# A change to a kernel

A Trainium2 kernel in raw Bass. Each change is traced through the code before it is run; then its result is given, and at the end why.

## The inputs

From the reference program:

~~~python
kernel_name = 'mk_audio_tower_d1_tok_audfeat768_r4_405c2b'
~~~

The reference program's inputs, by name, type and shape:

~~~text
x: float32 [4, 1024, 192]
L0_tok_w_dw: float32 [192, 1, 7]
L0_tok_b_dw: float32 [192]
L0_tok_w_pw: float32 [192, 192, 1]
L0_tok_b_pw: float32 [192]
L0_tok_gamma: float32 [192]
L0_tok_beta: float32 [192]
L0_attn_Wq: float32 [192, 192]
L0_attn_Wk: float32 [192, 192]
L0_attn_Wv: float32 [192, 192]
L0_attn_Wo: float32 [192, 192]
L0_ffn_Wg: float32 [192, 8]
L0_ffn_bg: float32 [8]
L0_ffn_W1: float32 [8, 192, 768]
L0_ffn_b1: float32 [8, 768]
L0_ffn_W2: float32 [8, 768, 192]
L0_ffn_b2: float32 [8, 192]
L0_ffn_Wv: float32 [192]
L0_ffn_bv: float32 []
L0_ffn_Wm: float32 [192]
L0_ffn_bm: float32 []
L0_ffn_Wo: float32 [2, 192]
L0_ffn_bo: float32 [192]
L0_ffn_bk_scale: float32 []
~~~

## The kernel

This version passes the check below. Parts that the changes do not touch are left out, as marked.

~~~python
from contextlib import ExitStack
import concourse.bass as bass
from concourse import mybir
P = 128
F32 = mybir.dt.float32
I32 = mybir.dt.int32
BF16 = mybir.dt.bfloat16
ALU = mybir.AluOpType
ACT = mybir.ActivationFunctionType
AX = mybir.AxisListType.X
B, S, D = 4, 1024, 192
DC = D // 2
DL = D - 128
TAPS = 7
HALO = TAPS // 2
N = S // 2
NT = N // P
TT = B * NT
NC = D // 2 + 1
NS = D // 2 - 1
NF = NT // 2
QT = N // 4
HEADS, HD = 12, 16
QUAD = 32
HG = HEADS // 4
HR = HD + 1
HC4 = 4 * HR
PARTS = 3
Q_PART = ((0,), (1,), (2,), (0, 1))
K_PART = ((0, 1), (0, 1), (0, 1), (2,))
FOUR = len(Q_PART)
STACK_LOADS = 2 * FOUR
PAIRS = HEADS // 2
def pair_units(j, g):
    return [(j, tuple(range(4 * g + 2 * i, 4 * g + 2 * i + 2))) for i in range(2)]
GROUPS = [pair_units(0, g) for g in range(HG)]
for g in range(HG):
    GROUPS += [[(j, tuple(range(4 * g, 4 * g + 4)))] for j in (3, 2)] + [pair_units(1, g)]
UNITS = [unit for group in GROUPS for unit in group]
NU = len(UNITS)
LAST_OF_HEADS = [max(n for n, (j, heads) in enumerate(UNITS) if heads[0] // 4 == g) for g in range(HG)]
E, HID = 8, 768
HC = HID // P
UPS = HC // 2
SLOT_TILES = TT + E - 1
EARLY = TT - NT
SURE = -(-(EARLY * P - E * (P - 1)) // P)
PASSES = (slice(0, EARLY), slice(EARLY, TT))
KEEP = int(N * (1.0 - 0.6))
LCH = 32
CH = N // LCH
GR = 4
SL = LCH // GR
LEVELS = CH.bit_length() - 1
GROUP_SCALE = 2.0 ** -7
EPS_LN = 1e-5
EPS_ATTN = 2e-12
V_MAX, CLAMP = 3.0, 10.0
MAGIC = float(0x5F3759DF)
RSQRT_ROUNDS = 3
class Steps:
    def __init__(self, eng, sem):
        self.eng, self.sem, self.count = eng, sem, 0
    def mark(self, ins):
        ins.then_inc(self.sem, 1)
        self.count += 1
        return ins
    def settle(self, but=0):
        self.eng.wait_ge(self.sem, self.count - but)
    def then(self, ins):
        self.mark(ins)
        self.settle()
def ahead(eng, sem, value):
    if not (isinstance(value, int) and value <= 0):
        eng.wait_ge(sem, value)
def build(nc, t):
    with ExitStack() as ctx:
        def sb(name, shape, dt=F32):
            return ctx.enter_context(nc.sbuf_tensor(name, shape, dt))
        def sem(name):
            return ctx.enter_context(nc.semaphore(name))
        ring = [ctx.enter_context(nc.psum_tensor(f"ring{i}", [P, 2, 512], F32)) for i in range(2)]
        att_all = ctx.enter_context(nc.psum_tensor("att", [P, HG, 512], F32))
        att = [att_all[:, i, :] for i in range(HG)]
        misc = ctx.enter_context(nc.psum_tensor("misc", [P, 512], F32))
        def squares(u):
            j, heads = UNITS[u]
            return (prob if len(heads) == 2 else prob4)[:, u % 4, :, 0:N - P * j]
        def turn_bank(b):
            return ring[b % 2] if b < B - 1 else att_all[:, 0:2, :]
        def slots_bank(i, slot):
            return ring[1][:, slot, :] if isinstance(i, int) and i < 2 else att[slot]
        ring4 = [r[:, :, :].rearrange("p a (b n) -> p (a b) n", b=2) for r in ring]
        wdw = sb("wdw", [P, 2, TAPS])
        vec2 = sb("vec2", [P, 2, 2])
        wpw = sb("wpw", [P, 2, D])
        dft_c = sb("dft_c", [P, 2, D])
        gamma = sb("gamma", [P, D])
        beta = sb("beta", [P, D])
# ... lines 100 to 129 left out
        def of_parity(ap, h):
            return ap.rearrange("p (n four) -> p n four", four=4)[:, :, 2 * h:2 * h + 2]
        def in_pairs(ap):
            return ap.rearrange("p (n two) -> p n two", two=2)
        def rows_of(h):
            return slice(DL * h, DL * h + DL)
        w1b_area = sb("w1b", [P, E * HID])
# ... lines 137 to 145 left out
        conv = wide[:, 0:S].rearrange("p (h n) -> p h n", h=2)
# ... lines 147 to 155 left out
        HALF = N // 2
        PACKED = N + HALF
        def long_tokens(ap, h):
            return ap[:, HALF * h:HALF * h + HALF]
        def short_tokens(ap, h):
            return ap[DL * h:DL * h + DL, N:PACKED]
# ... lines 162 to 164 left out
        def parts_in(area, first):
            return [area[:, first + i * HALF:first + (i + 1) * HALF].bitcast(BF16) for i in range(PARTS)]
        assert 2 * PARTS * HALF <= 2 * HID
        q_parts, k_parts, s_parts = parts_in(q_area, 0), parts_in(k_area, 0), parts_in(q_area, PARTS * HALF)
# ... lines 169 to 183 left out
        h_all = sb("h_all", [P, TT, D])
        x2_all = sb("x2_all", [P, TT, D])
        stats = sb("stats", [P, NT, 6])
        mv = sb("mv", [P, NT, 2])
        nx = sb("nx", [P, NT])
        ny = sb("ny", [P, NT])
# ... lines 190 to 264 left out
        def dram(name, shape, dt=F32):
            return nc.dram_tensor(name, shape, dt, kind="Internal").ap()
        part_dram = [dram(f"{n}_parts", (PARTS, HD, HEADS, N), BF16) for n in "qk"]
# ... lines 268 to 278 left out
        s_wa = sem("attention_weights_loaded")
# ... lines 280 to 292 left out
        q1_ready, q2_ready, q3_ready = sem("q_part1"), sem("q_part2"), sem("q_part3")
        k1_ready, k2_ready, k3_ready = sem("k_part1"), sem("k_part2"), sem("k_part3")
        q_rest, k_rest, s_rest = sem("q_rest"), sem("k_rest"), sem("short_rest")
        s1_ready, s2_ready, s3_ready = sem("short_part1"), sem("short_part2"), sem("short_part3")
        s_part_out = [sem("q_parts_stored"), sem("k_parts_stored")]
        s_stack = sem("stacks_loaded")
# ... lines 299 to 301 left out
        v_copied = sem("v_copied")
# ... lines 303 to 317 left out
        t2_done, t2_copied = sem("x2_transposed"), sem("x2T_copied")
        lg_done = sem("logits_done")
# ... lines 320 to 348 left out
        CONV = [(wdw, "w_dw"), (vec2, "vec2"), (ident, "ident")]
        FRONT = [(wpw, "w_pw"), (dft_c, "dft_c"), (cos_n, "cos_n"), (sin_n, "sin_n")]
        ATTN = [(gamma, "gamma"), (beta, "beta"), (wq, "wq"), (wk, "wk"), (wv, "wv"),
                (wo, "wo"), (pick, "pick"), (sel, "sel"), (pref, "pref"), (steps, "steps"), (ones, "ones")]
        MOE = [(tri_strict, "tri_strict"), (rev, "rev"), (thr, "thr"), (tidx, "tidx"), (wgm, "wgm"),
               (wvrow, "wvrow"), (bvcol, "bvcol"), (onecol, "onecol"), (scale3, "scale3"), (token_row, "token_row"),
               (lane_tab, "lane_tab"), (dump_tab, "dump_tab"),
               (b1t, "b1t")]
        TILE_PAIRS = (SLOT_TILES - 1) // 2
        LAST_PAIR = TILE_PAIRS - 1
        assert SLOT_TILES % 2 == 1
        IN_DRAM = SLOT_TILES - 2
        assert SURE == 5 and SURE % 2 == 1
        TAPS_EARLY = 5
        WARM_START, WARM_CONV, WARM_FOLD = 26, 26, 20
        WARM_PROJECT, WARM_EXPERTS, WARM_FEATURES, WARM_ROWS = 56, 32, 14, 10
        def order(front, project, attend):
            front(0)
            project(0)
            front(1)
            attend(0)
            project(1)
            for b in range(1, B):
                if b + 1 < B:
                    front(b + 1)
                attend(b)
                if b + 1 < B:
                    project(b + 1)
        def load_rows(eng, dst, dram_, parts):
            if len(parts) == 1:
                src = dram_[parts[0]].rearrange("d h n -> d (h n)")[:, None, :].to_broadcast([HD, 2, HEADS * N])
            else:
                src = dram_[0:2].rearrange("i d h n -> d i (h n)")
            eng.dma_start(dst.rearrange("p h n -> p (h n)"), src).then_inc(s_stack, 16)
        def store_parts(eng, b, h, parts, ready):
            if b > 0:
                eng.wait_ge(s_stack, 16 * STACK_LOADS * b)
            for i in range(PARTS):
                rows = part_dram[h][i].rearrange("d h n -> (d h) n")
                eng.wait_ge(ready[i], b + 1)
                eng.dma_start(rows[0:P, :], parts[i]).then_inc(s_part_out[h], 16)
                eng.wait_ge((s1_ready, s2_ready, s3_ready)[i], b + 1)
                eng.dma_start(rows[P:D, :], s_parts[i][rows_of(h), :]).then_inc(s_part_out[h], 16)
        def store_out(eng, odd):
            for i in range(2):
                for b in range(odd, B, 2):
                    eng.wait_ge(out_ready, B * i + b + 1)
                    first = NT * b + 2 * i
                    eng.dma_start(t["out"][P * first:P * first + 2 * P, :].rearrange("(n p) d -> p n d", p=P),
                                  h_all[:, first:first + 2, :]).then_inc(s_out, 16)
        @block.sync
        def _(sp):
            def load(dst, name, s):
                sp.dma_start(dst if isinstance(dst, bass.AP) else dst[:], t[name]).then_inc(s, 16)
            def load_x(b):
                if b > 0:
                    sp.wait_ge(tap_sums_done, min(b, 2))
                    sp.wait_ge(conv_done, 2 * b)
                sp.dma_start(xin[:, 0, HALO:HALO + S], t["x"][b, 0:P, :]).then_inc(s_x, 16)
                for h in range(2):
                    first = HALO - 2 * h
                    sp.dma_start(xin[rows_of(h), 1, first:first + S], t["x"][b, P:D, :]).then_inc(s_x, 16)
            load_x(0)
            for dst, name in FRONT:
                load(dst, name, s_wf)
            for dst, name in ATTN:
                load(dst, name, s_wa)
            load_x(1)
            def front(b):
                if 0 < b < B - 1:
                    sp.wait_ge(s_stack, 16 * STACK_LOADS * b)
                    load_x(b + 1)
            def project(b):
                store_parts(sp, b, 0, q_parts, (q1_ready, q2_ready, q3_ready))
                sp.wait_ge(s_part_out[0], 16 * 2 * PARTS * (b + 1))
                if b > 0:
                    sp.wait_ge(s_done, NU * b)
                for j, parts in enumerate(Q_PART):
                    load_rows(sp, q_stack[j::FOUR, :, :], part_dram[0], parts)
            def save_x2(b):
                sp.wait_ge(x2_ready, b + 1)
                rows = x2_dram[N * b:N * b + N, :].rearrange("(n p) d -> p n d", p=P)
                tiles = slice(NT * b, NT * b + NT)
                sp.dma_start(rows[:, :, 0:D], x2_all[:, tiles, :]).then_inc(s_saved, 16)
                sp.dma_start(rows[:, :, D:2 * P], x2_all[:, tiles, P:D]).then_inc(s_saved, 16)
            def attend(b):
                if b > 0:
                    save_x2(b - 1)
# ... lines 437 to 444 left out
            sp.wait_ge(conv_done, 2 * B)
            sp.wait_ge(s_stack, 16 * STACK_LOADS * B)
            sp.dma_start(w2[:], t["w2"]).then_inc(s_w2, 16)
            sp.wait_ge(s_done, NU * B)
# ... lines 449 to 483 left out
        def _(pool):
            minus_one = pool.to_reg(-1.0)
            nc.gpsimd.memset(idle[:], 0.0).then_inc(idle_zeroed, 1)
            nc.gpsimd.memset(xin[:, :, 0:HALO - 2], 0.0).then_inc(pool_step, 1)
            nc.gpsimd.memset(xin[:, 0, HALO - 2:HALO], 0.0).then_inc(pool_step, 1)
            nc.gpsimd.memset(xin[:, :, HALO + S:], 0.0).then_inc(zeroed, 1)
            nc.gpsimd.memset(va[:], 0.0).then_inc(pool_step, 1)
            pool.wait_ge(pool_step, 3)
            nc.gpsimd.memset(va[:, :, :, HD:HD + 1], 1.0).then_inc(zeroed, 1)
            def front(b):
                pass
            def project(b):
                store_parts(pool, b, 1, k_parts, (k1_ready, k2_ready, k3_ready))
            def attend(b):
                if b == B - 1:
                    pool.wait_ge(v_done, B)
                    nc.gpsimd.memset(xnT[DC:DC + 1, 1, :], 1.0).then_inc(ones_rows, 1)
                    pool.wait_ge(q3_ready, B)
                    pool.wait_ge(k3_ready, B)
                    pool.wait_ge(k2_ready, B)
                    nc.gpsimd.memset(x2T[DC:DC + 1, 1, :], 1.0).then_inc(ones_rows, 1)
                for n in range(NU):
                    pool.wait_ge(sq_done, NU * b + n + 1)
                    diag = squares(n)[:, :, 0:P]
                    nc.gpsimd.affine_select(diag, diag, [[0, len(UNITS[n][1])], [1, P]], ALU.is_ge, minus_one,
                                            base=0, channel_multiplier=-1).then_inc(p_ready, 1)
            order(front, project, attend)
            def gather(i, slot):
                if i == 0:
                    pool.wait_ge(s_saved, 32 * (B - 1))
                    pool.wait_ge(slots_named, 1)
                    pool.wait_ge(back_done, 2 * B)
                if i == SURE:
                    pool.wait_ge(s_saved, 32 * B)
                    pool.wait_ge(slots_named, 2)
                ahead(pool, xst_done, i - 1)
                known = x2_dram[0:N * (B - 1 if i < SURE else B), :]
                nc.gpsimd.indirect_dma_start(xs[slot], None, known,
                                             bass.IndirectOffsetOnAxis(source_i[:, i:i + 1], 0)).then_inc(s_xs[slot], 16)
            def store_slots(i, slot):
                if i == IN_DRAM:
                    pool.wait_ge(s_lane, 16)
                if i == SURE:
                    pool.wait_ge(slots_named, 2)
                pool.wait_ge(vc_ready, i + 1)
                nc.gpsimd.indirect_dma_start(ffn_dram, bass.IndirectOffsetOnAxis(target_i[:, i:i + 1], 0),
                                             ys[slot], None).then_inc(s_ys[slot], 16)
            for i in range(SURE):
                gather(i, i % 2)
            pool.wait_ge(s_vzero, 16)
            for i in range(SLOT_TILES):
                store_slots(i, i % 2)
# ... lines 536 to 538 left out
        def _(act):
            def front(b):
                act.wait_ge(col_done, 2 * b + 1)
                if b > 0:
                    act.wait_ge(row_done, b)
                else:
                    act.wait_ge(gh_zeroed, 1)
                nc.scalar.activation(gh[0:1, 0, D:D + NC], ring[1][0:1, 1, 0:NC], ACT.Copy).then_inc(gh_copied, 1)
                act.wait_ge(col_done, 2 * b + 2)
                nc.scalar.activation(gh[:, :, 0:D], ring[0][:, :, 0:D], ACT.Copy).then_inc(gh_copied, 1)
                if b > 0:
                    prefixes(b - 1)
                act.wait_ge(row_done, b + 1)
                if b > 0:
                    act.wait_ge(xn_ready, b)
                    act.wait_ge(xt_done, 2 * b)
                nc.scalar.activation(y[:, 0:2, 0:NC], ring4[1][:, 0:2, NS:D], ACT.Copy).then_inc(a_copied, 1)
                nc.scalar.activation(xn[:, 0:2, 0:NS], ring4[1][:, 0:2, 0:NS], ACT.Copy).then_inc(a_copied, 1)
            def attend(b):
                if b == B - 1:
                    for done in range(B - 1):
                        turned(done)
                if b == 0:
                    act.wait_ge(s_wa, 16 * len(ATTN))
                for n in range(NU):
                    j, heads = UNITS[n]
                    act.wait_ge(s_done, NU * b + n + 1)
                    if n == 0 and b > 0:
                        act.wait_ge(wo_done, b)
                    if n >= 4 or b > 0:
                        act.wait_ge(av_done, NU * b + n - 3)
                    bank = (ring if len(heads) == 2 else ring4)[n % 2]
                    nc.scalar.activation(squares(n), bank[:, :, 0:N - P * j], ACT.Square,
                                         bias=ones[:, 0:1], scale=0.25).then_inc(sq_done, 1)
                    if b == B - 1 and n == 3:
                        exponents(0)
            def sums(b):
                for g in range(HG):
                    act.wait_ge(av_done, NU * b + LAST_OF_HEADS[g] + 1)
                    if g == 0 and b > 0:
                        act.wait_ge(tok_done, 2 * b)
                    nc.scalar.activation(oT[:, g, :], att[g], ACT.Copy).then_inc(ot_copied, 1)
            def turned_back(b):
                act.wait_ge(back_done, 2 * b + 2)
                nc.scalar.activation(att_T, ring_packed[0], ACT.Copy).then_inc(back_copied, 1)
            def project(b):
                if b == 0:
                    copy_taps(1)
                if b > 0:
                    act.wait_ge(v_done, b)
                for c in range(2):
                    act.wait_ge(xt_done, 2 * b + c + 1)
                    nc.scalar.activation((xn_long, xn_short)[c], ring[0][:, c, :], ACT.Copy).then_inc(xt_copied, 1)
                if b > 0:
                    sums(b - 1)
                for source, total, into, ready, freed in (
                        (q_done, q_sum, q_parts, q1_ready, s_part_out[0]), (q_done, k_sum, k_parts, k1_ready, s_part_out[1]),
                        (k_done, s_sum, s_parts, s1_ready, s_part_out[1])):
                    act.wait_ge(source, b + 1)
                    if b > 0:
                        act.wait_ge(freed, 16 * 2 * PARTS * b)
                    nc.scalar.activation(into[0], total, ACT.Copy).then_inc(ready, 1)
                for left, into, left_ready, ready in ((q_left, q_parts, q_rest, q2_ready), (k_left, k_parts, k_rest, k2_ready),
                                                      (s_left, s_parts, s_rest, s2_ready)):
                    act.wait_ge(left_ready, b + 1)
                    nc.scalar.activation(into[1], left, ACT.Copy).then_inc(ready, 1)
                act.wait_ge(v_done, b + 1)
                if b == 0:
                    act.wait_ge(zeroed, 2)
                else:
                    act.wait_ge(av_done, NU * b)
                nc.scalar.activation(va[:, :, :, 0:HD],
                                     ring4[1][:, :, 0:D].rearrange("p t (h d) -> p t h d", d=HD),
                                     ACT.Copy).then_inc(v_copied, 1)
                if b > 0:
                    turned_back(b - 1)
                    act.wait_ge(s_done, NU * b)
                act.wait_ge(s_part_out[1], 16 * 2 * PARTS * (b + 1))
                for j, parts in enumerate(K_PART):
                    load_rows(act, k_stack[j::FOUR, :, :], part_dram[1], parts)
                if b == B - 1:
                    prefixes(b)
            def prefixes(b):
                act.wait_ge(pre_done, b + 1)
                nc.scalar.activation(pref[0:NT, :], misc[0:NT, 2 * P:2 * P + HG * HC4], ACT.Copy
                                     ).then_inc(pre_copied, 1)
# ... lines 625 to 629 left out
            def copy_taps(n):
                act.wait_ge(tap_sums_done, n + 1)
                nc.scalar.activation(conv_s, att[n], ACT.Identity, bias=vec2[:, 0, 1:2]).then_inc(tap_sums_copied, 1)
            copy_taps(0)
            def exponents(n):
                act.wait_ge(nd_ready, n + 1)
                nc.scalar.activation(ex[:, PASSES[n], :], ex[:, PASSES[n], :], ACT.Exp).then_inc(ex_ready, 1)
            def turned(b):
                act.wait_ge(t2_done, b + 1)
                if b == 0:
                    act.wait_ge(k3_ready, B)
                if b >= 2:
                    act.wait_ge(lg_done, b - 1)
                nc.scalar.activation((xnT, x2T)[b % 2][0:DC, :, :], turn_bank(b)[0:DC, :, :],
                                     ACT.Copy).then_inc(t2_copied, 1)
# ... lines 645 to 648 left out
            def copy_slots(i, slot):
                act.wait_ge(xst_done, i + 1)
                ahead(act, up_done, i - 1)
                nc.scalar.activation(xsT[slot][:], slots_bank(i, slot)[:, 0:2 * P].rearrange("p (c n) -> p c n", c=2),
                                     ACT.Copy).then_inc(xst_copied, 1)
            def gelu(i, slot):
                act.wait_ge(w1_fetched, 3 * i + 3)
                act.wait_ge(up_done, i + 1)
                ahead(act, dn_done, i - 1)
                for c in range(HC):
                    nc.scalar.activation(hT[slot][:, c, :], ring[slot][:, c % 2, P * (c // 2):P * (c // 2) + P],
                                         ACT.Gelu_apprx_tanh, bias=b1_col[slot][:, c:c + 1]
                                         ).then_inc(gelu_done, 1)
            def pair(i, last=False):
                gelu(2 * i + 1, 1)
                copy_slots(2 * i + 2, 0)
                gelu(2 * i + 2, 0)
                if not last:
                    copy_slots(2 * i + 3, 1)
# ... lines 668 to 682 left out
        def _(dve):
            st = Steps(dve, dve_step)
            def convolve(b, halves=(0, 1), some=range(TAPS)):
                dve.wait_ge(s_x, 48 * (b + 1))
                if b == 0:
                    dve.wait_ge(s_wc, 16 * len(CONV))
                if b > 0:
                    dve.wait_ge(pw_done, 2 * b)
# ... lines 691 to 699 left out
                        if tap == 0:
                            ins = nc.vector.tensor_scalar(dst, src, w, vec2[:, 0, c:c + 1], ALU.mult, ALU.add)
                        else:
                            st.settle(but=len(chains) - 1)
                            ins = nc.vector.scalar_tensor_tensor(dst, src, w, dst, ALU.mult, ALU.add)
                        st.mark(ins)
                if TAPS - 1 in some:
                    st.settle()
                    nc.vector.tensor_scalar(nz[:, 0:1], nz[:, 0:1], 1.0, None, ALU.mult).then_inc(conv_done, len(halves))
            def layernorm(src, dst):
                for i in range(NT):
                    st.mark(nc.vector.bn_stats(stats[:, i, :], src(i)))
                st.settle()
                for i in range(NT):
                    st.mark(nc.vector.bn_aggr(mv[:, i, :], stats[:, i, :]))
                st.settle()
                st.then(nc.vector.tensor_scalar(nx[:], mv[:, :, 1], EPS_LN, None, ALU.add))
                st.then(nc.vector.tensor_scalar(ny[:].bitcast(I32), nx[:].bitcast(I32), -0.5, MAGIC,
                                                ALU.mult, ALU.add))
                for _ in range(RSQRT_ROUNDS):
                    st.then(nc.vector.tensor_tensor(nz[:], ny[:], ny[:], ALU.mult))
                    st.then(nc.vector.scalar_tensor_tensor(nz[:], nz[:], -0.5, nx[:], ALU.mult, ALU.mult))
                    st.then(nc.vector.scalar_tensor_tensor(ny[:], nz[:], 1.5, ny[:], ALU.add, ALU.mult))
                for i in range(NT):
                    st.mark(nc.vector.tensor_scalar(dst(i), src(i), mv[:, i, 0:1], ny[:, i:i + 1],
                                                    ALU.subtract, ALU.mult))
                st.settle()
            def pool(b):
                V = nc.vector
                even_n = N // 2
                def gather(into, bank, c):
                    st.then(V.tensor_reduce(into, bank, AX, ALU.max))
                    st.then(V.tensor_scalar(into, into, vec2[:, 1, c:c + 1], 0.0, ALU.add, ALU.max))
                def fold(of, low, high, h):
                    near, far = of[:, 0:P], of[:, even_n - h:even_n - h - P:-1]
                    V.tensor_tensor(low, near, far, ALU.add).then_inc(pool_done, 1)
                    V.tensor_tensor(high[:, 1 - h:], near[:, 1 - h:], far[:, 1 - h:], ALU.subtract).then_inc(pool_done, 1)
                dve.wait_ge(pw_done, 2 * b + 1)
                if b > 0:
# ... lines 739 to 746 left out
            def untangle(b):
                dve.wait_ge(row_done, b + 1)
                if b > 0:
                    dve.wait_ge(xt_done, 2 * b)
                st.mark(nc.vector.tensor_copy(y[:, 2:4, 0:NC], ring4[1][:, 2:4, NS:D]))
                nc.vector.tensor_copy(xn[:, 2:4, 0:NS], ring4[1][:, 2:4, 0:NS]).then_inc(y_done, 1)
                st.settle()
                dve.wait_ge(y_done, b + 1)
                dve.wait_ge(a_copied, 2 * (b + 1))
                sine = xn[:, :, 0:NS]
                st.then(nc.vector.tensor_tensor(y[:, :, D - 1:NC - 1:-1], y[:, :, 1:NC - 1], sine, ALU.add))
                st.then(nc.vector.tensor_tensor(y[:, :, 1:NC - 1], y[:, :, 1:NC - 1], sine, ALU.subtract))
            def normalise(b):
                layernorm(lambda i: y[:, i, :], lambda i: y[:, i, :])
                if b == 0:
                    dve.wait_ge(s_wa, 16 * len(ATTN))
                else:
                    dve.wait_ge(xt_done, 2 * b)
                hb = h_all[:, NT * b:NT * b + NT, :]
                g3 = gamma[:, None, :].to_broadcast([P, NT, D])
                b3 = beta[:, None, :].to_broadcast([P, NT, D])
                st.then(nc.vector.tensor_tensor(hb, y[:], g3, ALU.mult))
                st.then(nc.vector.tensor_tensor(hb, hb, b3, ALU.add))
                layernorm(lambda i: h_all[:, NT * b + i, :], lambda i: xn[:, i, :])
                nc.vector.tensor_copy(nz[:, 0:1], xn[:, 0, 0:1]).then_inc(xn_ready, 1)
            def front(b):
                pool(b)
                if b == 0:
                    convolve(1, (0,))
                if b >= 2:
                    add_attended(b - 2)
                    normalise_again(b - 2)
                untangle(b)
                normalise(b)
                if b == 0:
                    convolve(1, (1,))
                elif b < B - 1:
                    convolve(b + 1, (0,))
            def project(b):
                if 0 < b < B - 1:
                    convolve(b + 1, (1,), range(TAPS_EARLY))
                for total, into, left, ready, left_ready in ((q_sum, q_parts, q_left, q1_ready, q_rest),
                                                             (k_sum, k_parts, k_left, k1_ready, k_rest),
                                                             (s_sum, s_parts, s_left, s1_ready, s_rest)):
                    if left_ready is s_rest and b > 0:
                        dve.wait_ge(av_done, NU * b)
                    dve.wait_ge(ready, b + 1)
                    nc.vector.tensor_tensor(left, total, into[0], ALU.subtract).then_inc(left_ready, 1)
                for into, left, ready, left_ready, last_ready in ((q_parts, q_left, q2_ready, q_rest, q3_ready),
                                                                  (k_parts, k_left, k2_ready, k_rest, k3_ready),
                                                                  (s_parts, s_left, s2_ready, s_rest, s3_ready)):
                    dve.wait_ge(left_ready, b + 1)
                    dve.wait_ge(ready, b + 1)
                    nc.vector.tensor_tensor(into[2], left, into[1], ALU.subtract).then_inc(last_ready, 1)
                dve.wait_ge(s3_ready, b + 1)
                if b > 0:
                    divide(b - 1)
                    if b < B - 1:
                        convolve(b + 1, (1,), range(TAPS_EARLY, TAPS))
                if b == B - 1:
                    add_attended(b - 1)
                    normalise_again(b - 1)
            def attend(b):
                if b == B - 1:
                    choose(0)
                    place(0)
                    name_tiles(0)
                    name_slots(0)
            def normalise_again(b):
                layernorm(lambda i: h_all[:, NT * b + i, :], lambda i: x2_all[:, NT * b + i, 0:D])
                nc.vector.tensor_copy(nz[:, 0:1], x2_all[:, NT * b, 0:1]).then_inc(x2_ready, 1)
            def divide(b):
                for a in range(2):
                    dve.wait_ge(tok_done, 2 * b + a + 1)
                    st.then(nc.vector.reciprocal(rden[:, a, :], by_token[:, a, :, HD]))
                    nc.vector.tensor_tensor(attended[:, a, :, :], by_token[:, a, :, 0:HD],
                                            rden[:, a, :, None].to_broadcast([P, 2 * HEADS, HD]), ALU.mult
                                            ).then_inc(o_ready, 1)
            def add_attended(b):
                dve.wait_ge(wo_done, b + 1)
                hb = h_all[:, NT * b:NT * b + NT, :].rearrange("p (a i) d -> p a i d", a=2)
                st.then(nc.vector.tensor_tensor(hb, hb, projected, ALU.add))
                nc.vector.tensor_copy(nz[:, 0:1], h_all[:, NT * b, 0:1]).then_inc(attn_added, 1)
            V = nc.vector
# ... lines 831 to 974 left out
            def fetch_w1(i, slot, bias=True):
                e = dve.value_load(te_i[0:1, bass.ds(i, 1)], min_val=0, max_val=E - 1)
                ahead(dve, up_done, i - 1)
                V.tensor_copy(w1_wide[slot], w1a[:, bass.ds(e * HID, HID)]).then_inc(w1_fetched, 1)
                V.tensor_copy(w1_pair[slot], w1b[:, bass.ds(e * (HID // 2), HID // 2)]).then_inc(w1_fetched, 1)
                if bias:
                    fetch_bias(i, slot, e)
            def fetch_bias(i, slot, e):
                ahead(dve, gelu_done, HC * (i - 1))
                V.tensor_copy(b1_col[slot], b1t[:, bass.ds(e * HC, HC)]).then_inc(w1_fetched, 1)
            def count_higher(i):
                b = i // NT
                if i > 1:
                    st.settle(but=1)
                st.mark(V.tensor_scalar((junk, junk2)[i % 2], wide[:, N * b:N * b + N], score[:, i:i + 1], None,
                                        ALU.is_gt, ALU.add, accum_out=pos[:, i:i + 1]))
# ... lines 991 to 1087 left out
            def times(dst, later, earlier):
                st.then(V.tensor_tensor(gp[:], later[:, :, None, :].to_broadcast([P, 4, 4, 4]),
                                        earlier.rearrange("p k j -> p j k")[:, None, :, :]
                                        .to_broadcast([P, 4, 4, 4]), ALU.mult))
                return V.tensor_reduce(dst, gp[:], AX, ALU.add)
# ... lines 1093 to 1174 left out
        def _(pe):
            def keep_clock(n, bank=att[2]):
                for _ in range(n):
                    nc.tensor.matmul(bank[:, 0:2 * P], idle[:, 0:P], idle[:], start=True, stop=True)
            def pointwise(b):
                if b > 0:
                    pe.wait_ge(gh_copied, 2 * b)
                    pe.wait_ge(y_done, b)
                    pe.wait_ge(a_copied, 2 * b)
                    pe.wait_ge(v_copied, b)
                for h in range(2):
                    pe.wait_ge(conv_done, 2 * b + 1 + h)
                    nc.tensor.matmul(ring[1][rows_of(h), 0, :], wpw[:, 0, P:D], conv[:, h, :], start=True, stop=False)
                if b > 0:
                    pe.wait_ge(s_rest, b)
                    ahead(pe, back_copied, b - 1)
                for h in range(2):
                    nc.tensor.matmul(ring[0][:, h, :], wpw[:, 0, 0:P], conv[:, h, :], start=True, stop=False)
                if b < 2:
                    pe.wait_ge(tap_sums_copied, b + 1)
                for h in range(2):
                    last = nc.tensor.matmul(ring[0][:, h, :], wpw[rows_of(h), 1, 0:P], conv_s[rows_of(h), :],
                                            start=False, stop=True)
                last.then_inc(pw_done, 1)
                for h in range(2):
                    last = nc.tensor.matmul(ring[1][rows_of(h), 0, :], wpw[rows_of(h), 1, P:D], conv_s[rows_of(h), :],
                                            start=False, stop=True)
                last.then_inc(pw_done, 1)
            def transform(b):
                middle = ring[1][:, 1, 0:NC]
                parts = ((even, even_s, slice(0, NC)), (odd, odd_s, slice(NC, D)))
                pe.wait_ge(pool_done, 8 * b + 4)
                for i in range(NF):
                    for src, _, dst in parts:
# ... lines 1209 to 1231 left out
                last.then_inc(row_done, 1)
            def turn_channels(src, wait, done):
                for i in range(NT):
                    wait(i)
                    h, k = divmod(i, 2)
                    last = nc.tensor.transpose(long_tokens(ring_packed[0], h)[:, P * k:P * k + P], src[:, i, 0:P], ident[:])
                last.then_inc(done, 1)
                for k in range(2):
                    for h in range(2):
                        last = nc.tensor.matmul(short_tokens(ring_packed[0], h)[:, P * k:P * k + P],
                                                src[:, 2 * h + k, P:D], ident[:], start=True, stop=True)
                last.then_inc(done, 1)
            def by_tokens(out, src, w):
                for i in range(NT):
                    h, k = divmod(i, 2)
                    nc.tensor.matmul(out[i], long_tokens(src, h)[:, P * k:P * k + P], w[:, 0, :], start=(k == 0), stop=False)
                for k in range(2):
                    for h in range(2):
                        last = nc.tensor.matmul(out[2 * h + k], short_tokens(src, h)[:, P * k:P * k + P],
                                                w[DL * h:DL * h + DL, 1, :], start=False, stop=(k == 1))
                return last
            def project(b):
                pe.wait_ge(xn_ready, b + 1)
                if b > 0:
                    pe.wait_ge(sq_done, NU * b)
                for c in range(2):
                    for i in range(NT):
                        if c == 0:
                            last = nc.tensor.transpose(ring[0][:, 0, P * i:P * i + P], xn[:, i, 0:P], ident[:])
                        else:
                            for h in range(2):
                                last = nc.tensor.matmul(ring[0][rows_of(h), 1, P * i:P * i + P], xn[:, i, P:D], ident[:],
                                                        start=True, stop=True)
                    last.then_inc(xt_done, 1)
                if b == 0:
                    keep_clock(10, misc)
                pe.wait_ge(xt_copied, 2 * b + 1)
                nc.tensor.matmul(q_sum, wq[:, 0, 0:P], xn_long, start=True, stop=False)
                pe.wait_ge(xt_copied, 2 * b + 2)
                nc.tensor.matmul(k_sum, wk[:, 0, 0:P], xn_long, start=True, stop=False)
                for h, w in enumerate((wq, wk)):
                    nc.tensor.matmul(s_sum[rows_of(h), :], w[:, 0, P:D], xn_long, start=True, stop=False)
                for h, (total, w) in enumerate(((q_sum, wq), (k_sum, wk))):
                    last = nc.tensor.matmul(total, w[rows_of(h), 1, 0:P], xn_short[rows_of(h), :], start=False, stop=True)
                last.then_inc(q_done, 1)
                for h, w in enumerate((wq, wk)):
                    last = nc.tensor.matmul(s_sum[rows_of(h), :], w[rows_of(h), 1, P:D], xn_short[rows_of(h), :],
                                            start=False, stop=True)
                last.then_inc(k_done, 1)
                if b > 0:
                    turn_attended(b - 1)
                pe.wait_ge(q_rest, b + 1)
                for i in range(NT):
                    nc.tensor.matmul(ring4[1][:, i, 0:D], xn_long[:, P * i:P * i + P], wv[:, 0, :], start=(i % 2 == 0), stop=False)
                for k in range(2):
                    for h in range(2):
                        i = 2 * h + k
                        last = nc.tensor.matmul(ring4[1][:, i, 0:D], xn_short[rows_of(h), P * i:P * i + P],
                                                wv[rows_of(h), 1, :], start=False, stop=(k == 1))
                last.then_inc(v_done, 1)
                if b > 0:
                    pe.wait_ge(s_rest, b + 1)
                    turn_back(b - 1)
                else:
                    keep_clock(8, misc)
                if b == B - 1:
                    prefixes(b)
                    output(b - 1)
            def prefixes(b):
                pe.wait_ge(v_copied, b + 1)
                for j in range(NT):
                    last = nc.tensor.matmul(misc[0:NT, 2 * P:2 * P + HG * HC4], steps[:, j, :],
                                            va[:, j, :, 0:HR], start=(j == 0), stop=(j == NT - 1))
                last.then_inc(pre_done, 1)
# ... lines 1306 to 1317 left out
            def turn_back(b):
                turn_channels(att_tok, lambda i: pe.wait_ge(o_ready, 2 * b + i // 2 + 1), back_done)
            def output(b):
                pe.wait_ge(back_copied, b + 1)
                by_tokens([projected[:, i // 2, i % 2, :] for i in range(NT)], att_T, wo).then_inc(wo_done, 1)
            def attend(b):
                pe.wait_ge(s_stack, 16 * STACK_LOADS * (b + 1))
                def scores(n):
                    j, heads = UNITS[n]
                    bank = (ring if len(heads) == 2 else ring4)[n % 2]
                    if n == 1 and b < B - 1:
                        pe.wait_ge(y_done, b + 2)
                        pe.wait_ge(a_copied, 2 * (b + 2))
                    if n >= 2:
                        pe.wait_ge(sq_done, NU * b + n - 1)
                    for at, h in enumerate(heads):
                        last = nc.tensor.matmul(bank[:, at, 0:N - P * j],
                                                k_stack[:, h, P * j:P * j + P], q_stack[:, h, P * j:N],
                                                start=True, stop=True)
                    last.then_inc(s_done, 1)
                def values(n):
                    j, heads = UNITS[n]
                    if n == 0 and b > 0:
                        pe.wait_ge(attn_added, b)
                    pe.wait_ge(p_ready, NU * b + n + 1)
                    for at, h in enumerate(heads):
                        g, q = divmod(h, 4)
                        last = nc.tensor.matmul(att[g][QUAD * q:QUAD * q + QUAD, P * j:N],
                                                va[:, j, h, :], squares(n)[:, at, :],
                                                start=(j == 0), stop=(j == 1))
                    last.then_inc(av_done, 1)
                first = [sum(len(group) for group in GROUPS[:i]) for i in range(len(GROUPS) + 1)]
                for n in range(NU + 2):
                    if n < NU:
                        scores(n)
                    if b == B - 1 and n == 0:
                        count(0)
                    for i in range(len(GROUPS)):
                        if first[i + 1] - 1 == n - 2:
                            for u in range(first[i], first[i + 1]):
                                values(u)
            def turn(b):
                pe.wait_ge(x2_ready, b + 1)
                if b >= 2:
                    pe.wait_ge(t2_copied, b - 1)
                for c in range(2):
                    for i in range(NT):
                        last = nc.tensor.transpose(turn_bank(b)[0:DC, c, P * i:P * i + P],
                                                   x2_all[:, NT * b + i, DC * c:DC * c + DC], ident[:])
                last.then_inc(t2_done, 1)
            def count(n):
                pe.wait_ge(oh_ready, n + 1)
                chosen = oh[:, PASSES[n], :].rearrange("p t e -> p (t e)")
                w = chosen.shape[1]
                nc.tensor.matmul(misc[:, 2 * P:2 * P + w], tri_strict[:], chosen, start=True, stop=True)
                nc.tensor.matmul(misc[:, 3 * P:3 * P + w], ones[:], chosen, start=True, stop=True).then_inc(cnt_done, 1)
            def find_tokens(n):
                pe.wait_ge(pos_ready, n + 1)
                for i in range(PASSES[n].start, PASSES[n].stop):
                    last = nc.tensor.matmul(misc[:, 2 * P:2 * P + 2 * SLOT_TILES], lane_hot[:, i, :],
                                            by_slot[:, i, :, :].rearrange("p k i -> p (k i)"),
                                            start=(i == PASSES[n].start), stop=(i == PASSES[n].stop - 1))
                last.then_inc(slots_found, 1)
            def logits(b):
                for i in range(NT):
                    at = 16 * (NT * b + i)
                    for c in range(2):
                        last = nc.tensor.matmul(misc[:, at:at + E + 1],
                                                (xnT, x2T)[b % 2][0:DC + c, c, P * i:P * i + P],
                                                wgm[0:DC + c, c, :], start=(c == 0), stop=(c == 1))
                last.then_inc(lg_done, 1)
            def sum_taps(b):
                for tap in range(TAPS):
                    last = nc.tensor.matmul(att[b], taps[:, tap, :], of_parity(xin[:, 1, tap:tap + S], 0),
                                            start=(tap == 0), stop=(tap == TAPS - 1))
                last.then_inc(tap_sums_done, 1)
# ... lines 1394 to 1400 left out
            keep_clock(WARM_CONV)
            pe.wait_ge(s_wf, 16 * len(FRONT))
            pointwise(0)
            keep_clock(WARM_FOLD)
# ... lines 1405 to 1408 left out
            keep_clock(WARM_PROJECT)
            pe.wait_ge(s_wa, 16 * len(ATTN))
            project(0)
            pointwise(1)
# ... lines 1413 to 1416 left out
            for b in range(1, B):
                if b + 1 < B:
                    pointwise(b + 1)
                    output(b - 1)
                    transform(b + 1)
                if b + 1 == B:
                    pe.wait_ge(s_wm, 16 * len(MOE))
                    pe.wait_ge(ones_rows, 2)
                    turn(0)
                    turn(1)
                    for done in range(b):
                        if done == b - 1:
                            turn(done)
                        pe.wait_ge(t2_copied, done + 1)
                        logits(done)
                attend(b)
                if b + 1 < B:
                    project(b + 1)
            pe.wait_ge(sq_done, NU * B)
            find_tokens(0)
            turn_attended(B - 1)
            keep_clock(6, ring[1][:, 0, :])
            turn_back(B - 1)
            keep_clock(6, ring[1][:, 0, :])
            output(B - 1)
            keep_clock(8, ring[0][:, 1, :])
            def turn_slots(i, slot, loads):
                pe.wait_ge(s_xs[slot], 16 * loads)
                ahead(pe, xst_copied, i - 1)
                bank = slots_bank(i, slot)
                nc.tensor.transpose(bank[:, 0:P], xs[slot][:, 0:P], ident[:])
                nc.tensor.transpose(bank[:, P:2 * P], xs[slot][:, P:2 * P], ident[:]).then_inc(xst_done, 1)
# ... lines 1449 to 1461 left out
            def down(i, slot):
                e = pe.value_load(te_i[0:1, bass.ds(i, 1)], min_val=0, max_val=E - 1)
                ahead(pe, ys_copied, i)
                for c in range(HC):
                    if c % 2 == 0:
                        pe.wait_ge(gelu_done, HC * i + c + 2)
                    last = nc.tensor.matmul(att[2][:, 0:D], hT[slot][:, c, :],
                                            w2[:, bass.ds((e * HC + c) * D, D)],
                                            start=(c == 0), stop=(c == HC - 1))
                last.then_inc(dn_done, 1)
            def expert_pair(i, last=False):
                up(2 * i + 1, 1)
                turn_slots(2 * i + 2, 0, i + 2)
                down(2 * i, 0)
                up(2 * i + 2, 0)
                if not last:
                    turn_slots(2 * i + 3, 1, i + 2)
                down(2 * i + 1, 1)
# ... lines 1480 to 1550 left out
    def chunked(w):
        return np.ascontiguousarray(w.reshape(2, DC, -1).transpose(1, 0, 2))
    o = {}
    def long_short(w):
        return np.ascontiguousarray(np.stack([w[:P], np.concatenate([w[P:], w[P:]])], 1))
# ... lines 1556 to 1561 left out
    def by_dim(w):
        return w.T.reshape(D, HEADS, HD).transpose(0, 2, 1).reshape(D, D)
# ... lines 1564 to 1626 left out
def kernel(**inputs):
# ... lines 1628 to 1632 left out
    for name, a in layouts(inputs, np).items():
        arrays[f"in_{name}"] = a
        t[name] = nc.dram_tensor(f"in_{name}", a.shape, mybir.dt.from_np(a.dtype), kind="ExternalInput").ap()
    t["out"] = nc.dram_tensor("out_0", (B * N, D), F32, kind="ExternalOutput").ap()
# ... lines 1637 to 1640 left out
~~~

## The check

Each version is built for the chip and then run in the instruction-level simulator with its race detector on. The run must end, and the outputs must be finite and agree with the reference within bounds. A version can fail by a data race, a semaphore race, a deadlock, NaN or inf, wrong values, a read of memory that it has not written, or a refusal by the build. The simulator fills memory that was never written with NaN and refuses most reads of bytes that still belong to an earlier tile. The race detector takes semaphore waits and drains, with what follows from them, as order. Queue order serves between TensorE's matmuls and transposes, except in the row-tile case below; on another engine it does not order a compute instruction's write after an earlier compute instruction's read, whatever the distance. It also counts as data races, when nothing orders them, two engines on one PSUM bank and 32-partition quadrant, reads included; two matmuls from different row tiles of one tiling mode into one bank and quadrant; and two Pool instructions in which different Q7 cores both read or both write the same 16 partitions, the cores being counted from each operand's start partition. A wait on an engine's compute instruction covers its earlier compute instructions. Most reads of SBUF or PSUM bytes last written under another tensor's name are refused, padding included.

## Change 1, to the kernel above

~~~diff
--- before.py
+++ after.py
@@ -360,6 +360,7 @@
         IN_DRAM = SLOT_TILES - 2
         assert SURE == 5 and SURE % 2 == 1
         TAPS_EARLY = 5
+        LOGITS_AT, COUNT_AT = 1, 5
         WARM_START, WARM_CONV, WARM_FOLD = 26, 26, 20
         WARM_PROJECT, WARM_EXPERTS, WARM_FEATURES, WARM_ROWS = 56, 32, 14, 10
         def order(front, project, attend):
@@ -380,15 +381,6 @@
             else:
                 src = dram_[0:2].rearrange("i d h n -> d i (h n)")
             eng.dma_start(dst.rearrange("p h n -> p (h n)"), src).then_inc(s_stack, 16)
-        def store_parts(eng, b, h, parts, ready):
-            if b > 0:
-                eng.wait_ge(s_stack, 16 * STACK_LOADS * b)
-            for i in range(PARTS):
-                rows = part_dram[h][i].rearrange("d h n -> (d h) n")
-                eng.wait_ge(ready[i], b + 1)
-                eng.dma_start(rows[0:P, :], parts[i]).then_inc(s_part_out[h], 16)
-                eng.wait_ge((s1_ready, s2_ready, s3_ready)[i], b + 1)
-                eng.dma_start(rows[P:D, :], s_parts[i][rows_of(h), :]).then_inc(s_part_out[h], 16)
         def store_out(eng, odd):
             for i in range(2):
                 for b in range(odd, B, 2):
@@ -419,7 +411,17 @@
                     sp.wait_ge(s_stack, 16 * STACK_LOADS * b)
                     load_x(b + 1)
             def project(b):
-                store_parts(sp, b, 0, q_parts, (q1_ready, q2_ready, q3_ready))
+                if b > 0:
+                    sp.wait_ge(s_stack, 16 * STACK_LOADS * b)
+                for i in range(PARTS):
+                    rows = [d[i].rearrange("d h n -> (d h) n") for d in part_dram]
+                    sp.wait_ge((q1_ready, q2_ready, q3_ready)[i], b + 1)
+                    sp.dma_start(rows[0][0:P, :], q_parts[i]).then_inc(s_part_out[0], 16)
+                    sp.wait_ge((k1_ready, k2_ready, k3_ready)[i], b + 1)
+                    sp.dma_start(rows[1][0:P, :], k_parts[i]).then_inc(s_part_out[1], 16)
+                    sp.wait_ge((s1_ready, s2_ready, s3_ready)[i], b + 1)
+                    for h in range(2):
+                        sp.dma_start(rows[h][P:D, :], s_parts[i][rows_of(h), :]).then_inc(s_part_out[h], 16)
                 sp.wait_ge(s_part_out[0], 16 * 2 * PARTS * (b + 1))
                 if b > 0:
                     sp.wait_ge(s_done, NU * b)
@@ -493,7 +495,7 @@
             def front(b):
                 pass
             def project(b):
-                store_parts(pool, b, 1, k_parts, (k1_ready, k2_ready, k3_ready))
+                pass
             def attend(b):
                 if b == B - 1:
                     pool.wait_ge(v_done, B)
@@ -570,7 +572,7 @@
                     bank = (ring if len(heads) == 2 else ring4)[n % 2]
                     nc.scalar.activation(squares(n), bank[:, :, 0:N - P * j], ACT.Square,
                                          bias=ones[:, 0:1], scale=0.25).then_inc(sq_done, 1)
-                    if b == B - 1 and n == 3:
+                    if b == B - 1 and n == COUNT_AT + 1:
                         exponents(0)
             def sums(b):
                 for g in range(HG):
@@ -706,7 +708,7 @@
                 if TAPS - 1 in some:
                     st.settle()
                     nc.vector.tensor_scalar(nz[:, 0:1], nz[:, 0:1], 1.0, None, ALU.mult).then_inc(conv_done, len(halves))
-            def layernorm(src, dst):
+            def layernorm(src, dst, affine=None):
                 for i in range(NT):
                     st.mark(nc.vector.bn_stats(stats[:, i, :], src(i)))
                 st.settle()
@@ -720,6 +722,9 @@
                     st.then(nc.vector.tensor_tensor(nz[:], ny[:], ny[:], ALU.mult))
                     st.then(nc.vector.scalar_tensor_tensor(nz[:], nz[:], -0.5, nx[:], ALU.mult, ALU.mult))
                     st.then(nc.vector.scalar_tensor_tensor(ny[:], nz[:], 1.5, ny[:], ALU.add, ALU.mult))
+                if affine is not None:
+                    affine()
+                    return
                 for i in range(NT):
                     st.mark(nc.vector.tensor_scalar(dst(i), src(i), mv[:, i, 0:1], ny[:, i:i + 1],
                                                     ALU.subtract, ALU.mult))
@@ -757,16 +762,20 @@
                 st.then(nc.vector.tensor_tensor(y[:, :, D - 1:NC - 1:-1], y[:, :, 1:NC - 1], sine, ALU.add))
                 st.then(nc.vector.tensor_tensor(y[:, :, 1:NC - 1], y[:, :, 1:NC - 1], sine, ALU.subtract))
             def normalise(b):
-                layernorm(lambda i: y[:, i, :], lambda i: y[:, i, :])
-                if b == 0:
-                    dve.wait_ge(s_wa, 16 * len(ATTN))
-                else:
+                def affine():
+                    if b == 0:
+                        dve.wait_ge(s_wa, 16 * len(ATTN))
+                    for i in range(NT):
+                        st.mark(nc.vector.scalar_tensor_tensor(y[:, i, :], y[:, i, :], mv[:, i, 0:1], gamma[:],
+                                                               ALU.subtract, ALU.mult))
+                    st.settle()
+                    for i in range(NT):
+                        st.mark(nc.vector.scalar_tensor_tensor(h_all[:, NT * b + i, :], y[:, i, :], ny[:, i:i + 1], beta[:],
+                                                               ALU.mult, ALU.add))
+                    st.settle()
+                layernorm(lambda i: y[:, i, :], None, affine)
+                if b > 0:
                     dve.wait_ge(xt_done, 2 * b)
-                hb = h_all[:, NT * b:NT * b + NT, :]
-                g3 = gamma[:, None, :].to_broadcast([P, NT, D])
-                b3 = beta[:, None, :].to_broadcast([P, NT, D])
-                st.then(nc.vector.tensor_tensor(hb, y[:], g3, ALU.mult))
-                st.then(nc.vector.tensor_tensor(hb, hb, b3, ALU.add))
                 layernorm(lambda i: h_all[:, NT * b + i, :], lambda i: xn[:, i, :])
                 nc.vector.tensor_copy(nz[:, 0:1], xn[:, 0, 0:1]).then_inc(xn_ready, 1)
             def front(b):
@@ -1182,9 +1191,13 @@
                     pe.wait_ge(y_done, b)
                     pe.wait_ge(a_copied, 2 * b)
                     pe.wait_ge(v_copied, b)
+                def short_outputs():
+                    for h in range(2):
+                        nc.tensor.matmul(ring[1][rows_of(h), 0, :], wpw[:, 0, P:D], conv[:, h, :], start=True, stop=False)
                 for h in range(2):
                     pe.wait_ge(conv_done, 2 * b + 1 + h)
-                    nc.tensor.matmul(ring[1][rows_of(h), 0, :], wpw[:, 0, P:D], conv[:, h, :], start=True, stop=False)
+                if b >= 2:
+                    short_outputs()
                 if b > 0:
                     pe.wait_ge(s_rest, b)
                     ahead(pe, back_copied, b - 1)
@@ -1196,6 +1209,10 @@
                     last = nc.tensor.matmul(ring[0][:, h, :], wpw[rows_of(h), 1, 0:P], conv_s[rows_of(h), :],
                                             start=False, stop=True)
                 last.then_inc(pw_done, 1)
+                if b < 2:
+                    if b > 0:
+                        pe.wait_ge(v_copied, b)
+                    short_outputs()
                 for h in range(2):
                     last = nc.tensor.matmul(ring[1][rows_of(h), 0, :], wpw[rows_of(h), 1, P:D], conv_s[rows_of(h), :],
                                             start=False, stop=True)
@@ -1350,7 +1367,10 @@
                 for n in range(NU + 2):
                     if n < NU:
                         scores(n)
-                    if b == B - 1 and n == 0:
+                    if b == B - 1 and n == LOGITS_AT:
+                        pe.wait_ge(t2_copied, B - 1)
+                        logits(B - 2)
+                    if b == B - 1 and n == COUNT_AT:
                         count(0)
                     for i in range(len(GROUPS)):
                         if first[i + 1] - 1 == n - 2:
@@ -1424,11 +1444,10 @@
                     pe.wait_ge(ones_rows, 2)
                     turn(0)
                     turn(1)
-                    for done in range(b):
-                        if done == b - 1:
-                            turn(done)
+                    for done in range(b - 1):
                         pe.wait_ge(t2_copied, done + 1)
                         logits(done)
+                    turn(b - 1)
                 attend(b)
                 if b + 1 < B:
                     project(b + 1)
~~~

### Trace

1. The diff, hunk by hunk.
 - Constants `LOGITS_AT, COUNT_AT = 1, 5` are added.
 - `store_parts` goes. SP's `project` now issues all twelve part stores per batch, on `s_part_out[0]` and `s_part_out[1]`. Pool's `project` is empty.
 - ACT's `exponents(0)` moves from n == 3 to n == 6 of `attend(3)`.
 - `layernorm` gains `affine`. `normalise` folds gamma and beta into `scalar_tensor_tensor` on `y`, `mv`, `ny` and `h_all`.
 - `pointwise`: the K=128 matmuls into `ring[1]` slot 0 come after the first `pw_done` for b < 2.
 - PE `attend(3)`: `logits(2)` runs after `scores(1)`, and `count(0)` after `scores(5)`.
 - PE main loop at b = 3: logits 0 and 1, then `turn(2)`, then `attend(3)`. The wait for `t2_copied` 3 no longer precedes `attend`.

2. SP stores. For b = 0, i = 0 SP waits on `q1_ready`, `k1_ready` and `s1_ready` at 1. ACT produces all three in a row, after q_done and k_done. Parts 2 and 3 come from ACT and DVE, with no dependence on SP inside the batch. Each `s_part_out[h]` gets 2 stores x 3 parts x 16 = 96, matching `16 * 2 * PARTS`. From b = 1, the `s_stack` wait of 128b still precedes overwriting of the DRAM parts. ACT's K loads wait for 96(b+1) on `s_part_out[1]`, and SP reaches those stores before its own waits for q. No cycle here.

3. Is the empty Pool `project` dangerous for the memsets of `xnT` and `x2T`? Pool lost its waits on `k1_ready`, the three s-ready semaphores and `s_stack`. The memsets keep `v_done` 4, then `q3_ready`, `k3_ready` and `k2_ready` at 4. Which areas `xnT` and `x2T` overlay is declared in left-out lines, so this place stays undecided.

4. `affine`. `ny` is written with `st.then`, and `mv` was settled earlier. The first loop writes y[:, i] over itself with scalar `mv[:, i, 0:1]` and tensor `gamma[:]`, then `st.settle()`. The second reads y, `ny` and `beta[:]` and writes `h_all`, then settles. All operands are [P, 192] fp32 in SBUF with [P,1] scalars, legal on DVE. The value is ((y - mean)·gamma)·rstd + beta, the same function. At b = 0 the `s_wa` wait precedes the gamma read. The `xt_done` wait of 2b still precedes the write of `xn`, the tensor PE transposes. Closed.

5. `pointwise`. At b = 0 both `conv_done` waits (1, 2) precede all matmuls. `ring[0]` receives start, then stop, then the first `pw_done`; `short_outputs` starts `ring[1]` slot 0, and the 64-row matmuls finish it before the second. At b = 1 `gh_copied` 2, `y_done` 1, `a_copied` 2 and `v_copied` 1 are still waited on before any `ring[1]` write. At b = 2 `short_outputs` stays first, after the same class of waits. `convolve(b)` waits for `pw_done` 2b, covering the later reads of `conv`. Ordered.

6. Does the later `count(0)` deadlock with ACT? ACT reaches `exponents(0)` after square 6, needing `s_done` for scores(6) and `av_done` for values(2). PE issues values(2) at n = 5 (group 1 ends at unit 3), after `count(0)`. `count(0)` needs `oh_ready`, from DVE's `choose(0)`, whose body is left out. The logits it would use are issued at n = 1, before `count`. scores(5) needs four squares of batch 3, and ACT does these with no `exponents` in between. No printed cycle.

7. Does `logits(2)` get its input? It waits for `t2_copied` 3. ACT's `turned(2)` waits for `t2_done` 3 and `lg_done` 1. PE has issued `turn(2)` and `logits(0)` by then, so ACT can proceed.

8. Who protects the PSUM output of `turn(2)`? `turn_bank(2)` with B = 4 is `ring[b % 2] if b < B - 1`, so `ring[0]`. It writes partitions 0 to 95, slots 0 and 1, columns 0 to 511. The reader is ACT's `turned(2)`: `turn_bank(b)[0:DC, :, :]`, increment `t2_copied` to 3.

9. The next PE work is `attend(3)`. Its first line waits for `s_stack` 16·8·4 = 512. Then scores(0) runs: `UNITS[0]` is (0, (0, 1)), two heads, so `bank` is `ring[0]`. The write is `bank[:, at, 0:512]` for at = 0 and 1, with `start=True`, all partitions. For n = 0 neither the n == 1 nor the n >= 2 wait applies. The overlap with the `turn(2)` output is complete.

10. Can the `s_stack` wait imply the copy? Its increments come from SP's q loads, which wait for `s_part_out[0]` 384 and `s_done` 3·NU, and from ACT's K loads in `project(3)`. ACT issues those before `attend(3)`, where `for done in range(B - 1): turned(done)` lives. None follows `turned(2)`. The waits inside `turn(2)` are `x2_ready` 3 and `t2_copied` 1, and the logits before it ask for `t2_copied` 1 and 2. None reaches 3.

11. In the earlier loop, done = 2 ran `turn(2)`, `t2_copied` 3 and `logits(2)`, all before `attend(3)`. Now the wait for 3 follows scores(0) and scores(1). ACT wakes on `t2_done` 3 to read `ring[0]` while PE, with no wait, overwrites it. The Trainium skill's PSUM page states that engines on one bank and quadrant at once collide, reads included, and that the hardware does not arbitrate. Queue order binds PE to itself only.

12. scores(1) goes to `ring[1]`, whose `turn(1)` output was covered by the `t2_copied` 2 wait. That one is ordered.

13. Weighing: the unordered pair is PE scores(0) of batch 3 against ACT `turned(2)` on `ring[0]`, both slots. No semaphore path exists on any schedule, so the race detector should report it; scores landing in the transposed x2 would be the value consequence, coming later. The Pool memsets are only an undecided possibility. The forecast is a data race.

Verdict before the run: it fails with a data race (chance of passing: 4 in 100).

### Result

The version failed with a data race.

~~~text
PsumBankConflict: PSUM bank conflict (core 0): Activation READ(ring0) and the earlier PE WRITE(ring0) both use PSUM bank 0, partitions 0-31, and nothing orders them: the earlier instruction is PE instruction #885 and engine Activation is only synchronized with PE instructions through #884.
Prior Instruction I-4840 :  PE Matmult wait:S[stacks_loaded]>=512 out=[dt.float32@ring0_set:[[1024, 128], [1, 512]]] in=[dt.bfloat16@w1b_set:[[12288, 128], [1, 512]], dt.bfloat16@w1b_set+6144:[[12288, 128], [1, 128]]] start_tensor_calc=True stop_tensor_calc=True tile_size=(128, 128) tile_position=(0, 0) 
Current Instruction I-983 : ACT Activation wait:S[logits_done]>=1 out=[dt.float32@xnT_set:[[1024, 96], [1, 1024]]] in=[dt.float32@ring0_set:[[1024, 96], [1, 1024]], 0, 1, 0] func=ActivationFunctionType.Copy  update:S[x2T_copied]++1
~~~

## Trying a fix

Steps 8 to 11 already found this. The message's PE Matmult waiting for stacks_loaded 512 is scores(0) of batch 3. The ACT read of ring0 that waits for logits_done 1 and raises x2T_copied is turned(2). PE needs t2_copied at 3 before scores(0).

~~~diff
--- before.py
+++ after.py
@@ -1449,4 +1449,5 @@
                         logits(done)
                     turn(b - 1)
+                    pe.wait_ge(t2_copied, b)
                 attend(b)
                 if b + 1 < B:
~~~

At b = 3 the wait asks for the third t2_copied, so turned(2) has read ring[0] before scores(0) writes it. ACT reaches turned(2) before its attend loop and needs only t2_done 3 and lg_done 1, both issued earlier by PE, so no cycle arises. logits(2) and count(0) keep their new places. What remains is a fault hidden behind this one, likely in left-out overlays, the DVE choose(0), or the reduced Pool waits. Chance of passing: 85 in 100.

The patched version passed the check.

The run confirms that holding `scores(0)` of batch 3 until `t2_copied` reaches 3 cures the race in the simulator; the patched version was not run on a chip. The overlap of `scores(0)` with ACT's copy was the fault itself. `scores(1)` writes the other ring, but it comes after `scores(0)` in PE's queue, so it now waits too. The wait at `LOGITS_AT` becomes redundant. The same wait could stand inside `attend`, just before `scores(0)`, if it is kept to `b == B - 1`. The forecast's remaining risks guessed at left-out lines; no hunk was tested alone.

## Why change 1 failed

The deciding rule comes from the check and the Trainium skill's PSUM page: two engines on one PSUM bank and quadrant must be ordered, reads included. In the kernel before the change, the loop awaited `t2_copied` 3 and ran `logits(2)` before `attend(3)`, and that wait protected `ring[0]`. A chip would be exposed too: that page says collisions are not arbitrated and colliding reads mostly return wrong data, and scores could replace the transpose before it is copied. How often the timing would hit was not run.

The trace in hindsight. The forecast before the first run was right. Step 9 decided it, and step 10 shut off `s_stack` as a hidden order. The counts hold on a recount: 16·8·4 = 512, `s_part_out` 384 after four batches, and `values(2)` at n = 5. Step 3, on the Pool memsets of `xnT` and `x2T`, and step 6, on `choose(0)`, rested on left-out lines. The patched version keeps both places, and its run shows no race or deadlock there in the simulator.

To carry over. When a wait for a PSUM copy-out is moved past other matmuls, list every bank and 32-partition quadrant those matmuls write. Any that the copy still reads needs another wait that orders the matmul after the copy. Such a wait helps only if it cannot pass without an increment that is itself ordered after the copy.
